# A change to a kernel

A Trainium2 kernel in raw Bass. Each change is traced through the code before it is run; then its result is given, and at the end why.

## The inputs

From the reference program:

~~~python
kernel_name = 'mk_xattn_seq_d2_seqx_r4_96f1b7'
~~~

The reference program's inputs, by name, type and shape:

~~~text
x: float32 [8, 256, 256]
ctx_1024: float32 [8, 256, 256]
L0_xattn_mmha_wq: float32 [256, 256]
L0_xattn_mmha_wq_b: float32 [256]
L0_xattn_mmha_wk: float32 [256, 256]
L0_xattn_mmha_wk_b: float32 [256]
L0_xattn_mmha_wv: float32 [256, 256]
L0_xattn_mmha_wv_b: float32 [256]
L0_xattn_mmha_wo: float32 [256, 256]
L0_xattn_mmha_wo_b: float32 [256]
L0_xattn_mha_wq: float32 [256, 256]
L0_xattn_mha_wq_b: float32 [256]
L0_xattn_mha_wk: float32 [256, 256]
L0_xattn_mha_wk_b: float32 [256]
L0_xattn_mha_wv: float32 [256, 256]
L0_xattn_mha_wv_b: float32 [256]
L0_xattn_mha_wo: float32 [256, 256]
L0_xattn_mha_wo_b: float32 [256]
L0_xattn_ln1_g: float32 [256]
L0_xattn_ln1_b: float32 [256]
L0_xattn_ln2_g: float32 [256]
L0_xattn_ln2_b: float32 [256]
L0_xattn_ln3_g: float32 [256]
L0_xattn_ln3_b: float32 [256]
L0_xattn_ffn_w1: float32 [256, 1024]
L0_xattn_ffn_b1: float32 [1024]
L0_xattn_ffn_w2: float32 [1024, 256]
L0_xattn_ffn_b2: float32 [256]
L1_xattn_sa_wq: float32 [256, 256]
L1_xattn_sa_bq: float32 [256]
L1_xattn_sa_wk: float32 [256, 256]
L1_xattn_sa_bk: float32 [256]
L1_xattn_sa_wv: float32 [256, 256]
L1_xattn_sa_bv: float32 [256]
L1_xattn_sa_wo: float32 [256, 256]
L1_xattn_sa_bo: float32 [256]
L1_xattn_ca_wq: float32 [256, 256]
L1_xattn_ca_bq: float32 [256]
L1_xattn_ca_wk: float32 [256, 256]
L1_xattn_ca_bk: float32 [256]
L1_xattn_ca_wv: float32 [256, 256]
L1_xattn_ca_bv: float32 [256]
L1_xattn_ca_wo: float32 [256, 256]
L1_xattn_ca_bo: float32 [256]
L1_xattn_ln1_g: float32 [256]
L1_xattn_ln1_b: float32 [256]
L1_xattn_ln2_g: float32 [256]
L1_xattn_ln2_b: float32 [256]
L1_xattn_ln3_g: float32 [256]
L1_xattn_ln3_b: float32 [256]
L1_xattn_router_w: float32 [256, 8]
L1_xattn_router_b: float32 [8]
L1_xattn_e_w1: float32 [8, 256, 1024]
L1_xattn_e_b1: float32 [8, 1024]
L1_xattn_e_w2: float32 [8, 1024, 256]
L1_xattn_e_b2: float32 [8, 256]
~~~

## The kernel

This version passes the check below. Parts that the changes do not touch are left out, as marked.

~~~python
from contextlib import ExitStack
import numpy as np
import concourse.bass as bass
from concourse import mybir
F32 = mybir.dt.float32
F32R = mybir.dt.float32r
BF16 = mybir.dt.bfloat16
U32 = mybir.dt.uint32
I32 = mybir.dt.int32
ALU = mybir.AluOpType
ACT = mybir.ActivationFunctionType
AX_X = mybir.AxisListType.X
P = 128
B, S, D = 8, 256, 256
H, DK = 16, 16
FF, E = 1024, 8
TILES = S // P
KC = D // P
FC = FF // P
HPC = H // KC
CALLS = 4
NCALL = CALLS * B
ALL_TILES = B * TILES
EPS = 1e-5
SCALE = DK ** -0.5
MASKED = -1e30
GROUP = 256
GT = GROUP // P
TOP = 2
REGION = 2 * B * S
EXPERT_TILES = REGION // GROUP
SLOT_TILES = (TOP * B * S + E * (GROUP - 1)) // GROUP
assert SLOT_TILES % 2 == 1
PAIRS = SLOT_TILES // 2
PLACES = SLOT_TILES + 2
X_TILES = E * EXPERT_TILES + 1
MORE = SLOT_TILES - E
TOKEN, EXPERT, SHARE = D, D + 1, D + 2
ROW = D + 3
SCATTERS = 16 * TOP * TILES
FILLED = 16 * E
FFN, FINAL = "ffn", "final"
PARTS = 3
Q_PART_OF_ROWS = (0, 0, 0, 1, 1, 2)
K_PART_OF_ROWS = (0, 1, 2, 0, 1, 0)
PRODUCT_ROWS = len(Q_PART_OF_ROWS) * DK
SHIFT_PARTS = 2
SCORE_ROWS = PRODUCT_ROWS + SHIFT_PARTS
CAUSAL = (True, False, True, False)
PRE, POST = (0, 1, FFN), (3, FINAL)
HALF = H // 2
CONTEXTS = 1
PROJECTIONS = ("k", "q", "v")
IN_HALVES = (1,)
WARM_ROWS, WARM_HALVES = 11, 5
WARM_NORM, WARM_EXPS = 10, 12
DRAIN = NCALL - 5
PROBS = 12
# ... lines 59 to 65 stand in the diff
                  "place": 1.0, "up": 3.8, "T": 2.8, "halve": 1.0, "split": 1.8, "ctx": 0.8},
       "gpsimd": {"mask": 1.3, "bias": 2.0, "ln": 1.8, "gain": 3.6, "q": 3.8, "k": 4.6, "scatter": 0.2},
       "sync": {"q": 5.4, "k": 4.5, "shift": 0, "store": 2.7, "fetch": 1.5, "context": 0}}
AT = {"later": 0.0, "pick": 65.9, "place": 68.9, "shares": (68.5, 71.0, 74.2, 83.3), "fill": 76.7, "ln": -10.4, "T": -5.8, "q": 0.4, "k": -0.5, "v": 6.4,
# ... lines 70 to 76 stand in the diff
CALL_OF_SLOT = "00000000111111112222222233333333"
ORDER = [(int(c), CALL_OF_SLOT[:n].count(c)) for n, c in enumerate(CALL_OF_SLOT)]
FFN_LATER = [0, 0, 0, 0.0, 0, 0.0, 0, 0]
def place_calls():
    return {call: n for n, call in enumerate(ORDER)}, {call: m for m, call in enumerate(call for call in ORDER if not CAUSAL[call[0]])}
CALL, CONTEXT = place_calls()
def by_three(lane, stage):
    return stage in POST and (stage != FINAL or lane < B - 1)
def plan_norm(at, lane, stage):
    return [(at, kind, lane, stage) for kind in (("ln", "scale", "gain") if by_three(lane, stage) else ("ln", "apply"))]
def plan_call(n):
    c, lane = ORDER[n]
    steps = [(AT[kind], kind, lane, c) for kind in ("T", "q", "k", "v", "bias", "shift", "turn", "out_T", "wo")]
    if c != 2:
        steps += plan_norm(AT["post_ln" if c in POST else "ln"], lane, c)
    if c in IN_HALVES:
        steps += [(AT["ctx"], "ctx", lane, c)]
    if not CAUSAL[c] and CONTEXT[c, lane] + CONTEXTS < 2 * B:
        steps += [(AT["context"], "context", lane, c)]
    for kind in ("max", "head", "mask") if CAUSAL[c] else ("max", "head"):
        pass_of = "max" if kind == "max" else "head"
        steps += [(AT[pass_of] + PACE[pass_of] * h, kind, lane, (c, h)) for h in range(H)]
    for half in range(2):
        steps += [(AT[f"weigh{half}"], kind, lane, (c, half)) for kind in ("weigh", "out")]
    if c == 1:
        later = FFN_LATER[lane]
        steps += plan_norm(AT["ffn_ln"] + later, lane, FFN) + [(AT["ffn_T"] + later, "T", lane, FFN), (AT["ffn_bias"] + later, "bias", lane, FFN)]
        steps += [(at + later, kind, lane, j) for kind in ("up", "down") for j, at in enumerate(AT[kind])]
    elif c == CALLS - 1:
        steps += plan_norm(AT["final_ln"], lane, FINAL) + [(AT["store"], "store", lane, FINAL)]
        later = AT["later"] * (B - 1 - lane)
        steps += [(AT[kind] + later, kind, lane, FINAL) for kind in ("final_T", "router", "pick", "rank", "place", "scatter")]
        steps += [(at + later, "share", lane, i) for i, at in enumerate(AT["shares"])]
        if lane in (B - 3, B - 2):
            steps += [(AT["fill"] + later, "fill", lane, FINAL)]
    if n == 1:
        steps = [(SECOND["ln" if kind == "apply" else kind] - SLOT if kind in SECOND or kind == "apply" else at, kind, lane, arg) for at, kind, lane, arg in steps]
    return [(n * SLOT + at, kind, lane, arg) for at, kind, lane, arg in steps]
def plan_fetches():
# ... lines 116 to 122 left out
    steps += [(at(c - 1, 1), "fetch", 0, ("bias", c)) for c in (2, 3)]
# ... lines 124 to 136 left out
    for _, kind, lane, arg in STEPS:
# ... lines 138 to 141 left out
USES = {"T": 1, "q": 1, "k": 1, "v": 1, "shift": 1, "turn": 2, "out_T": 1, "wo": 1, "up": 1, "down": 1, "final_T": 1, "router": 1, "rank": 1}
def count_work():
    uses, n = {}, 0
    for _, kind, lane, arg in STEPS:
# ... lines 146 to 154 left out
def build(nc, t, out):
    with ExitStack() as ctx:
# ... lines 157 to 160 left out
        ident = sb("ident", [P, P])
# ... lines 162 to 168 left out
        shared = (ident, minus_half, eps, w1, w2, w1_next, w2_next, b1_expert, tile_expert, tile_source)
        attention_part(nc, t, x_rows, slots_x, *shared)
        moe_part(nc, t, out, x_rows, slots_x, *shared)
def attention_part(nc, t, x_rows, slots_x, ident, minus_half, eps, w1, w2, w1_next, w2_next, b1_expert, tile_expert, tile_source):
    with ExitStack() as ctx:
# ... lines 174 to 179 left out
        def sem(name):
            return ctx.enter_context(nc.semaphore(name))
# ... lines 182 to 208 left out
        q_stack = ring(3, "q_stack", [P, H, S], BF16)
        k_stack = ring(3, "k_stack", [P, H, S], BF16)
        v = ring(3, "v", [P, TILES * H * VW + 2 * DK - VW])
# ... lines 212 to 218 left out
        u = sb("u", [P, H // 4, S])
        q_part = [sb(f"q_part{i}", [P, KC, S], BF16) for i in range(PARTS)]
        k_part = [sb(f"k_part{i}", [P, KC, S], BF16) for i in range(PARTS)]
        q_rest, k_rest = (sb(n, [P, KC, S]) for n in ("q_rest", "k_rest"))
        iota_e = sb("router_iota", [P, E])
        before = sb("before", [P, P], BF16)
        ones = sb("ones", [P, P], BF16)
# ... lines 226 to 251 left out
        neg_max = sb("neg_max", [P, TILES, H])
        neg_max_T = [sb(f"neg_max_T{i}", [H, S], BF16) for i in range(SHIFT_PARTS)]
        probs = ring(PROBS, "probs", [P, TILES * S])
        inv_sum = sb("inv_sum", [P, TILES, H])
# ... lines 256 to 265 left out
        consts = sem("consts")
# ... lines 267 to 284 left out
        gained = sem("gained")
        hT_high = sem("hT_high")
        hT_ready = sem("hT_ready")
        q_part_ready = [sem(f"q_part{i}_ready") for i in range(PARTS)]
        k_part_ready = [sem(f"k_part{i}_ready") for i in range(PARTS)]
        q_rest_ready = sem("q_rest_ready")
        k_rest_ready = sem("k_rest_ready")
        maxima_ready = sem("maxima_ready")
        v_ready = sem("v_ready")
        q_stacked = [sem(f"q_stacked{i}") for i in range(3)]
        k_stacked = [sem(f"k_stacked{i}") for i in range(3)]
        shift_T_ready = [sem(f"shift_T{i}_ready") for i in range(SHIFT_PARTS)]
        shift_stacked = [sem(f"shift_stacked{i}") for i in range(3)]
        s1_full = sem("s1_full")
        s1_free = sem("s1_free")
        s2_full = sem("s2_full")
        probs_ready = sem("probs_ready")
        masked = sem("masked")
        weighed = sem("weighed")
        u_ready = sem("u_ready")
        o_ready = sem("o_ready")
        oT_ready = sem("oT_ready")
        x_biased = sem("x_biased")
        x_ready = sem("x_ready")
        hidden_high = sem("hidden_high")
        hidden_ready = sem("hidden_ready")
        w_high = sem("w_high")
        w_low = sem("w_low")
        final_T_ready = sem("final_T_ready")
        both_ready = sem("both_ready")
        slots_ready = sem("slots_ready")
        scattered = sem("scattered")
        filled_rows = sem("filled_rows")
        counted = sem("counted")
        expert_loaded = sem("expert_loaded")
        gaps_ready = sem("gaps_ready")
        exps_ready = sem("exps_ready")
# ... lines 322 to 328 stand in the diff
            split = (FFN,) + IN_HALVES
            return sum(kind == "T" and s in split and PLACE["T", other, s] <= PLACE["T", lane, stage] for _, kind, other, s in STEPS)
        def context_halved(lane, c):
            return sum(kind == "ctx" and CONTEXT[s, other] <= CONTEXT[c, lane] for _, kind, other, s in STEPS)
        def split_of(c):
            return IN_HALVES.index(c) + 1
        def filled(kind, lane, arg, j=0):
            return WORK[kind, lane, arg, j][0] + 1
        def bank(kind, lane, arg, j=0):
            return work[WORK[kind, lane, arg, j][1]]
        def freed(kind, lane, arg, j=0):
            return work_free[WORK[kind, lane, arg, j][1]]
        def wait_past(engine, semaphore, count):
            if count > 0:
                engine.wait_ge(semaphore, count)
        def run(step, lag):
            own = [(when + lag.get(kind, 0), kind, lane, arg) for when, kind, lane, arg in STEPS if kind in step]
            for _, kind, lane, arg in sorted(own, key=lambda one: one[0]):
                step[kind](lane, arg)
        def norm_before(lane, stage):
            same = [(other, s) for _, kind, other, s in STEPS if kind == "ln" and use(s) == use(stage)]
            at = same.index((lane, stage))
            return same[at - 1] if at and by_three(*same[at - 1]) else None
        def wait_norm(engine, lane, stage):
            if by_three(lane, stage):
                engine.wait_ge(gained, nth("gain", lane, stage))
            else:
                engine.wait_ge(h_ready, nth("apply", lane, stage))
        def piece_of_weights(i):
            f = slice(2 * (i % 4), 2 * (i % 4) + 2)
            cols = slice(2 * P * (i % 4), 2 * P * (i % 4 + 1))
            return (w1[:, :, cols], w1_hi[:, :, cols], w1_lo[:, :, cols]) if i < 4 else (w2[:, f, :], w2_hi[:, f, :], w2_lo[:, f, :])
        def exps_done(n, hd):
            return n * H + hd + 1
        def probs_of(n, hd):
            return probs[(n * H + hd) % PROBS]
        STACKED = 16 * len(Q_PART_OF_ROWS)
        block = ctx.enter_context(nc.Block())
        @block.sync
        def _(sp):
# ... lines 369 to 384 left out
            def fetch(lane, what):
# ... lines 386 to 395 left out
                elif what == "router":
                    sp.dma_start(router_w[:], t["router_w"]).then_inc(loaded_router, 16)
                    sp.wait_ge(consts, 2)
                    sp.dma_start(slots_x[E * REGION:E * REGION + GROUP, :].rearrange("(p g) d -> p g d", g=GT), filler[:]).then_inc(filled_rows, 16)
                elif what == "expert":
                    sp.wait_ge(work_full, filled("down", B - 1, TILES - 1))
                    sp.dma_start(w1[:], t["expert_w1"][:, 0:KC, :]).then_inc(expert_loaded, 16)
                    sp.dma_start(w2[:], t["expert_w2"][:, 0:FC, :]).then_inc(expert_loaded, 16)
                    sp.dma_start(b1_expert[:, :, 0:FC], t["expert_b1"]).then_inc(expert_loaded, 16)
                elif what[0] == "second expert":
                    i, half = what[1], FC // 2
                    sp.dma_start(w1_next[:, i, :], t["expert_w1"][:, KC + i, :]).then_inc(expert_loaded, 16)
                    sp.dma_start(w2_next[:, i * half:(i + 1) * half, :], t["expert_w2"][:, FC + i * half:FC + (i + 1) * half, :]).then_inc(expert_loaded, 16)
                else:
                    part, c = what
                    if part == "bias":
                        sp.wait_ge(x_biased, nth("bias", B - 1, c - 2))
                        at = (3 + 2 * len(POST)) * D + E + (c - 2) * D
                        sp.dma_start(bo[c], t["row"][at:at + D].partition_broadcast(P)).then_inc(loaded_bo[c], 16)
                    else:
                        sp.wait_ge(work_full, filled("wo" if part == "o" else part, B - 1, c - 1))
                        load_weights(part, c)
            def next_context(lane, c):
                sp.wait_ge(work_full, filled("v", lane, c))
                load_context(CONTEXT[c, lane] + CONTEXTS)
            def stack_rows(stack, part, part_of_rows, i, done):
                for block, p in enumerate(part_of_rows):
                    if p == i:
                        sp.dma_start(stack[block * DK:(block + 1) * DK], part[i][:]).then_inc(done, 16)
            def stack_q(lane, c):
                n = CALL[c, lane]
                if n < ACT_STACKS:
                    return
                wait_past(sp, s2_full, (n - 2) * H)
                for i in range(PARTS):
                    sp.wait_ge(q_part_ready[i], nth("q", lane, c))
                    stack_rows(q_stack[n % 3], q_part, Q_PART_OF_ROWS, i, q_stacked[n % 3])
            def stack_k(lane, c):
                n = CALL[c, lane]
                wait_past(sp, s2_full, (n - 2) * H)
# ... lines 436 to 441 stand in the diff
                    sp.wait_ge(shift_T_ready[i], nth("shift", lane, c))
                    sp.dma_start(q_stack[buf][PRODUCT_ROWS + i:PRODUCT_ROWS + i + 1], neg_max_T[i][:]).then_inc(shift_stacked[buf], 16)
            def store(lane, _):
                wait_norm(sp, lane, FINAL)
                sp.dma_start(x_rows[0:P * ALL_TILES, :].rearrange("(p m) d -> p m d", p=P)[:, lane * TILES:(lane + 1) * TILES, :], x[lane]).then_inc(stored, 16)
            def fill(lane, _):
                later = lane == B - 2
                sp.wait_ge(counted, 2 if later else 1)
                if later:
                    sp.wait_ge(filled_rows, 16 + FILLED)
                for e in range(E):
                    at = sp.value_load(free_slot[int(later)][0:1, e:e + 1], min_val=0, max_val=E * REGION - 3 * GROUP)
                    if later:
                        sp.dma_start(slots_x[bass.ds(at, GROUP), :].rearrange("(p g) d -> p g d", g=GT), filler[:]).then_inc(filled_rows, 16)
                    else:
                        sp.dma_start(slots_x[bass.ds(at + GROUP, 2 * GROUP), :].rearrange("(r p g) d -> p r g d", r=2, g=GT), filler[:].unsqueeze(1).to_broadcast([P, 2, GT, ROW])).then_inc(filled_rows, 16)
            run({"fetch": fetch, "context": next_context, "q": stack_q, "k": stack_k, "shift": stack_shift, "store": store, "fill": fill}, LAG["sync"])
            sp.wait_ge(filled_rows, 16 + 2 * FILLED)
            sp.wait_ge(expert_loaded, 16 * 7)
            sp.wait_ge(stored, 16 * B)
            sp.wait_ge(scattered, SCATTERS * B)
        @block.gpsimd
        def _(pool):
            pool.memset(ident[:], 0.0)
            pool.memset(minus_half[:], -0.5)
            pool.memset(eps[:], EPS)
            pool.drain()
            pool.affine_select(out=ident[:], in_=ident[:], compare_op=ALU.not_equal, fill=1.0, base=0, pattern=[[-1, P]], channel_multiplier=1)
            pool.drain()
            pool.sem_inc(consts, 1)
            def inverse_root(lane, stage):
                k = use(stage)
                pool.wait_ge(var_ready, nth("ln", lane, stage))
                other = norm_before(lane, stage)
                if other:
                    pool.wait_ge(scaled, nth("scale", *other))
# ... lines 478 to 487 left out
            def gain_and_shift(lane, stage):
                pool.wait_ge(scaled, nth("scale", lane, stage))
                pool.sem_inc(gate, 1)
                pool.tensor_tensor(x[lane][:], x[lane][:], gain[stage].unsqueeze(1).to_broadcast([P, TILES, D]), ALU.mult)
                pool.drain()
                pool.tensor_tensor(x[lane][:], x[lane][:], shift[stage].unsqueeze(1).to_broadcast([P, TILES, D]), ALU.add).then_inc(gained, 1)
            def other_constants():
# ... lines 495 to 500 left out
                pool.memset(ones[:], 1.0)
# ... lines 502 to 508 left out
                pool.affine_select(out=before[:], in_=ones[:], compare_op=ALU.is_gt, fill=0.0, base=0, pattern=[[1, P]], channel_multiplier=-1)
                pool.affine_select(out=mask_qk[:, 1, :], in_=mask_qk[:, 1, :], compare_op=ALU.is_ge, fill=MASKED, base=0, pattern=[[-1, P]], channel_multiplier=1)
                pool.drain()
                pool.sem_inc(consts, 1)
            def add_bias(lane, stage):
# ... lines 514 to 517 left out
                pool.wait_ge(work_full, filled("T", lane, stage))
                pool.tensor_tensor(x[lane], x[lane], bo[stage].unsqueeze(1).to_broadcast([P, TILES, D]), ALU.add).then_inc(x_biased, 1)
# ... lines 520 to 545 left out
            run({"ln": lambda lane, stage: inverse_root(lane, stage) if (lane, stage) != (0, 0) else None, "gain": gain_and_shift, "bias": add_bias, "q": split_rest("q", q_rest, q_part, q_rest_ready, q_part_ready),
                 "k": split_rest("k", k_rest, k_part, k_rest_ready, k_part_ready), "mask": mask, "scatter": scatter}, LAG["gpsimd"])
        @block.tensor
        def _(pe):
            pe.wait_ge(consts, 1)
            def idle(turns, dst=pv):
                for _ in range(turns):
                    pe.transpose(dst[:, 0:P], ident[:], ident[:])
            def idle_at_end(lane, turns):
                if lane == B - 1:
                    pe.wait_ge(s1_free, NCALL * H)
                    idle(turns, s1[0])
            idle(WARM)
# ... lines 559 to 561 left out
            def transpose_rows(dst, src):
                for k in range(KC):
                    for i in range(TILES):
                        last = pe.transpose(dst[:, k * S + i * P:k * S + (i + 1) * P], src[:, i, k * P:(k + 1) * P], ident[:])
                return last
            def rows_T(lane, stage):
# ... lines 568 to 573 left out
                transpose_rows(take("T", lane, stage), src).then_inc(work_full, 1)
# ... lines 575 to 583 left out
            def wait_rows(lane, c):
                if c in IN_HALVES:
                    pe.wait_ge(hT_ready, halved(lane, c))
                else:
                    pe.wait_ge(hT_high, nth("T", lane, c))
            def wait_keys(lane, c):
                if CAUSAL[c]:
                    wait_rows(lane, c)
                elif c in IN_HALVES:
                    pe.wait_ge(cT_ready, context_halved(lane, c))
                else:
                    pe.wait_ge(context_in, 16 * (CONTEXT[c, lane] + 1))
            def project(kind, lane, c, halves, whole):
                dst = take(kind, lane, c)
                for half in range(KC):
                    cols = slice(half * P, (half + 1) * P)
                    for k in range(KC):
                        if c in IN_HALVES:
                            last = pair_products(dst[:, half * S:(half + 1) * S], [w[:, k, cols] for w in w_halves[kind]], [r[:, k, :] for r in halves], k == 0, k == KC - 1)
                        else:
                            last = pe.matmul(dst[:, half * S:(half + 1) * S], weights[kind][0][:, k, cols], whole[:, k, :], start=(k == 0), stop=(k == KC - 1))
                last.then_inc(work_full, 1)
            def project_q(lane, c):
                wait_weights("q", lane, c)
                wait_rows(lane, c)
                project("q", lane, c, (hT_hi, hT_lo), hT)
            def source_of_keys(lane, c):
                return ((hT_hi, hT_lo), hT) if CAUSAL[c] else ((cT_hi, cT_lo), cT)
            def project_k(lane, c):
                wait_weights("k", lane, c)
                wait_keys(lane, c)
                project("k", lane, c, *source_of_keys(lane, c))
            def project_v(lane, c):
                wait_weights("v", lane, c)
                wait_keys(lane, c)
                halves, whole = source_of_keys(lane, c)
                dst = take("v", lane, c)
                for i in range(TILES):
                    rows = slice(i * P, (i + 1) * P)
                    for k in range(KC):
                        if c in IN_HALVES:
                            last = pair_products(dst[:, i * D:(i + 1) * D], [r[:, k, rows] for r in halves], [w[:, k, :] for w in w_halves["v"]], k == 0, k == KC - 1)
                        else:
# ... lines 627 to 633 stand in the diff
                if n == 0 and hd == 0:
                    pe.wait_ge(consts, 2)
                if hd == 0:
                    pe.wait_ge(q_stacked[n % 3], STACKED * (n // 3 + 1))
                    pe.wait_ge(k_stacked[n % 3], STACKED * (n // 3 + 1))
                wait_past(pe, s1_free, n * H + hd + 1 - len(s1))
                dst = s1[hd % 2]
                q, k = q_stack[n % 3][0:PRODUCT_ROWS, hd, :], k_stack[n % 3][0:PRODUCT_ROWS, hd, :]
                if CAUSAL[c]:
                    pe.matmul(dst[:, 0:S], q[:, P:S], k, start=True, stop=True)
                    last = pe.matmul(dst[:, S:S + P], q[:, 0:P], k[:, 0:P], start=True, stop=True)
                else:
                    for qt in range(TILES):
                        last = pe.matmul(dst[:, qt * S:(qt + 1) * S], q[:, qt * P:(qt + 1) * P], k, start=True, stop=True)
                last.then_inc(s1_full, 1)
            def shift_T(lane, c):
                pe.wait_ge(maxima_ready, CALL[c, lane] + 1)
                dst = take("shift", lane, c)
                for qt in range(TILES):
                    last = pe.transpose(dst[0:H, qt * P:(qt + 1) * P], neg_max[:, qt, :], ident[:])
                last.then_inc(work_full, 1)
            def scores(lane, arg):
                c, hd = arg
                n = CALL[c, lane]
# ... lines 658 to 664 stand in the diff
                    pe.wait_ge(u_ready, weighed_so_far[0])
                    idle(WARM_EXPS)
                wait_past(pe, probs_ready, exps_done(n, hd - len(s2)))
                dst = s2[hd % 2]
                q, k = q_stack[n % 3][0:SCORE_ROWS, hd, :], k_stack[n % 3][0:SCORE_ROWS, hd, :]
                for kt in range(TILES):
                    q0 = kt * P if CAUSAL[c] else 0
                    last = pe.matmul(dst[:, kt * S:kt * S + S - q0], k[:, kt * P:(kt + 1) * P], q[:, q0:S], start=True, stop=True)
                last.then_inc(s2_full, 1)
            weighed_so_far = [0]
            def weigh_values(lane, arg):
                c, half = arg
                weighed_so_far[0] += 1
                n = CALL[c, lane]
                if half == 0:
                    pe.wait_ge(v_ready, nth("v", lane, c))
                wait_past(pe, u_ready, 2 * n + half)
                if CAUSAL[c]:
                    pe.wait_ge(masked, nth("mask", lane, (c, (half + 1) * HALF - 1)))
                else:
                    pe.wait_ge(probs_ready, exps_done(n, (half + 1) * HALF - 1))
                for g in range(HALF // 4):
                    for kt in range(TILES):
                        q0 = kt * P if CAUSAL[c] else 0
                        for j in range(4):
                            hd = half * HALF + 4 * g + j
                            last = pe.matmul(pv[32 * j:32 * j + 32, g * S + q0:(g + 1) * S], v[n % 3][:, (kt * H + hd) * VW:(kt * H + hd) * VW + 2 * DK],
                                             probs_of(n, hd)[:, kt * S:kt * S + S - q0], start=(kt == 0), stop=(kt == TILES - 1))
                last.then_inc(weighed, 1)
            def turn(lane, c):
                n = CALL[c, lane]
                if n == NCALL - 1:
                    idle_at_end(lane, WARM_TURN)
                pe.wait_ge(u_ready, 2 * n + 2)
                for qt in range(TILES):
                    dst = take("turn", lane, c, qt)
                    for g in range(H // 4):
                        last = pe.transpose(dst[:, g * P:(g + 1) * P], u[:, g, qt * P:(qt + 1) * P], ident[:])
# ... lines 703 to 719 left out
            def final_T(lane, stage):
                idle_at_end(lane, WARM_FINAL_T)
                dst = take("final_T", lane, stage)
                if 2 <= lane < B - 1:
                    idle(WARM_NORM, dst)
# ... lines 725 to 736 left out
            def rank(lane, stage):
# ... lines 738 to 740 left out
                for i in range(TILES + 1):
                    here = dst[:, i * E:(i + 1) * E]
                    for j in range(i):
                        last = pe.matmul(here, ones[:], both[:, j * E:(j + 1) * E], start=(j == 0), stop=(j == i - 1 and i == TILES))
# ... lines 745 to 764 left out
            run({"T": rows_T, "q": project_q, "k": project_k, "v": project_v, "max": scores_for_max,
# ... lines 766 to 769 left out
        def _(act):
            act.dma_start(columns[:], t["columns"]).then_inc(loaded_columns, 16)
            act.wait_ge(loaded_columns, 16)
            def rows_T(lane, stage):
                act.wait_ge(work_full, filled("T", lane, stage))
                src, (whole, hi) = bank("T", lane, stage), (hT_of[FFN], f_hi) if stage == FFN else (hT, hT_hi)
# ... lines 776 to 778 left out
                if stage != FFN and stage not in IN_HALVES:
                    for k in range(KC):
                        if stage in PRE:
                            last = act.activation(whole[:, k, :], src[:, k * S:(k + 1) * S], ACT.Identity, bias=pre_shift[stage][:, k:k + 1], scale=pre_gain[stage][:, k:k + 1])
                        else:
                            last = act.activation(whole[:, k, :], src[:, k * S:(k + 1) * S], ACT.Copy)
                    last.then_inc(freed("T", lane, stage), 1)
                    act.drain()
                    act.sem_inc(hT_high, 1)
                elif stage in PRE:
                    for k in range(KC):
                        last = act.activation(whole[:, k, :], src[:, k * S:(k + 1) * S], ACT.Identity, bias=pre_shift[stage][:, k:k + 1], scale=pre_gain[stage][:, k:k + 1])
                    last.then_inc(freed("T", lane, stage), 1)
                    act.drain()
                    act.activation(hi[:], whole[:], ACT.Copy).then_inc(hT_high, 1)
                else:
                    act.activation(hi[:].rearrange("p k s -> p (k s)"), src[:], ACT.Copy).then_inc(hT_high, 1)
            def split(_, arg):
                c, part = arg
                act.wait_ge(loaded_w[part], 16 * (c + 1))
                act.activation(w_hi[part][:], weights[part][0][:], ACT.Copy).then_inc(split_high, 1)
            def split_context(lane, c):
                act.wait_ge(context_in, 16 * (CONTEXT[c, lane] + 1))
                act.activation(cT_hi[:], cT[:], ACT.Copy).then_inc(context_high, 1)
            def scale(lane, stage):
                k = use(stage)
                act.wait_ge(rstd_ready, nth("ln", lane, stage))
                for i in range(TILES):
                    last = act.activation(x[lane][:, i, :], x[lane][:, i, :], ACT.Identity, scale=rstd[k][:, i:i + 1], bias=offset[k][:, i:i + 1])
                last.then_inc(scaled, 1)
            def final_T(lane, stage):
                act.wait_ge(work_full, filled("final_T", lane, stage))
                act.activation(hT_of[FINAL][:].rearrange("p k s -> p (k s)"), bank("final_T", lane, stage)[:], ACT.Copy).then_inc(final_T_ready, 1)
                act.drain()
                act.sem_inc(freed("final_T", lane, stage), 1)
            def first_part(kind, dst, bias, ready, stacked):
                def step(lane, c):
                    n = CALL[c, lane]
                    if n > 0:
                        act.wait_ge(stacked[(n - 1) % 3], STACKED * ((n - 1) // 3 + 1))
                    act.wait_ge(work_full, filled(kind, lane, c))
                    for half in range(KC):
# ... lines 821 to 836 stand in the diff
            def values(lane, c):
                if lane == 0 and c == 0:
                    act.wait_ge(consts, 2)
                act.wait_ge(work_full, filled("v", lane, c))
# ... lines 841 to 848 stand in the diff
                act.wait_ge(weighed, 2 * n + half + 1)
                act.activation(u[:, 2 * half:2 * half + 2, :].rearrange("p g s -> p (g s)"), pv[:], ACT.Copy).then_inc(u_ready, 1)
            def out_T(lane, c):
                act.wait_ge(work_full, filled("out_T", lane, c))
                for k in range(KC):
                    last = act.activation(oT[:, k, :], bank("out_T", lane, c)[:, k * S:(k + 1) * S], ACT.Identity, bias=bv[c][:, k:k + 1])
                last.then_inc(oT_ready, 1)
                act.drain()
                act.sem_inc(freed("out_T", lane, c), 1)
            def up(lane, j):
                if j == 0 and lane > 0:
                    act.wait_ge(work_full, filled("down", lane - 1, TILES - 1))
                act.wait_ge(work_full, filled("up", lane, j))
                for m in range(2):
                    f = 2 * j + m
                    act.activation(hidden[:, f, :], bank("up", lane, j)[:, m * S:(m + 1) * S], ACT.Relu, bias=b1[:, f:f + 1])
                act.drain()
                act.sem_inc(freed("up", lane, j), 1)
                act.activation(hidden_hi[:, 2 * j:2 * j + 2, :], hidden[:, 2 * j:2 * j + 2, :], ACT.Copy).then_inc(hidden_high, 1)
            def halve(_, i):
                if i == 0:
                    act.wait_ge(loaded_ffn, 16 * 2)
                w, hi, _ = piece_of_weights(i)
                act.activation(hi, w, ACT.Copy).then_inc(w_high, 1)
            def exps(lane, arg):
                c, hd = arg
                n = CALL[c, lane]
                width = S + P if CAUSAL[c] else TILES * S
                act.wait_ge(s2_full, n * H + hd + 1)
                if hd % HALF == PROBS % HALF:
                    wait_past(act, weighed, (n * H + hd - PROBS) // HALF + 1)
                act.activation(probs_of(n, hd)[:, 0:width], s2[hd % 2][:, 0:width], ACT.Exp, scale=SCALE).then_inc(probs_ready, 1)
            def share(lane, i):
                if i in (0, 2):
                    act.wait_ge(gaps_ready, 2 * lane + i // 2 + 1)
# ... lines 884 to 890 stand in the diff
        def _(dve):
            def norm(lane, stage):
                if stage == 0:
                    dve.wait_ge(x_in[lane], 16)
                if stage == FFN:
                    wait_past(dve, work_full, filled("T", lane - 1, FFN) if lane else 0)
                k = use(stage)
                other = norm_before(lane, stage)
                if other:
                    dve.wait_ge(rstd_ready, nth("ln", *other))
                for i in range(TILES):
                    dve.bn_stats(stats[k][:, i, :], x[lane][:, i, :])
                dve.drain()
                for i in range(TILES):
                    dve.bn_aggr(mean_var[k][:, i, :], stats[k][:, i, :])
                dve.drain()
                dve.sem_inc(var_ready, 1)
            o_read = [0]
            def take_o(reader):
                wait_past(dve, work_full, o_read[0])
                o_read[0] = reader
            def apply_norm(lane, stage):
                k = use(stage)
                if stage not in POST:
                    take_o(filled("T", lane, stage))
                if stage in POST:
                    for i in range(TILES):
                        dve.scalar_tensor_tensor(out=x[lane][:, i, :], in0=x[lane][:, i, :], scalar=mean_var[k][:, i, 0:1], in1=gain[stage], op0=ALU.subtract, op1=ALU.mult)
                    dve.drain()
                dve.wait_ge(rstd_ready, nth("ln", lane, stage))
                for i in range(TILES):
                    if stage in POST:
                        last = dve.scalar_tensor_tensor(out=x[lane][:, i, :], in0=x[lane][:, i, :], scalar=rstd[k][:, i:i + 1], in1=shift[stage], op0=ALU.mult, op1=ALU.add)
                    else:
                        last = dve.tensor_scalar(o[:, i, :], x[lane][:, i, :], mean_var[k][:, i, 0:1], rstd[k][:, i:i + 1], ALU.subtract, ALU.mult)
                last.then_inc(h_ready, 1)
                dve.drain()
            def rest(kind, first, dst, bias, first_ready, ready):
                def step(lane, c):
# ... lines 930 to 932 left out
                    for half in range(KC):
                        dve.scalar_tensor_tensor(out=dst[:, half, :], in0=bank(kind, lane, c)[:, half * S:(half + 1) * S], scalar=bias[c][:, half:half + 1],
# ... lines 935 to 939 left out
            def row_max(lane, arg):
                c, hd = arg
                n = CALL[c, lane]
                dve.wait_ge(s1_full, n * H + hd + 1)
# ... lines 944 to 949 left out
                if hd == H - 1:
                    dve.drain()
                    dve.sem_inc(maxima_ready, 1)
            def rest_of_shift(lane, c):
                dve.wait_ge(shift_T_ready[0], nth("shift", lane, c))
                dve.tensor_tensor(neg_max_T[1][:], bank("shift", lane, c)[0:H, 0:S], neg_max_T[0][:], ALU.subtract).then_inc(shift_T_ready[1], 1)
                dve.drain()
                dve.sem_inc(freed("shift", lane, c), 1)
            def normalise(lane, c):
                take_o(filled("out_T", lane, c))
                for qt in range(TILES):
# ... lines 961 to 964 left out
                    dve.tensor_tensor(o[:, qt, :].rearrange("p (h d) -> p h d", d=DK), src[:, :, 0:DK],
                                      inv_sum[:, qt, :].unsqueeze(2).to_broadcast([P, H, DK]), ALU.mult).then_inc(freed("turn", lane, c, qt), 1)
                dve.drain()
                dve.sem_inc(o_ready, 1)
            def attended(lane, c):
                dve.wait_ge(work_full, filled("wo", lane, c))
                dve.wait_ge(x_biased, nth("bias", lane, c))
                dve.tensor_tensor(x[lane], x[lane], bank("wo", lane, c)[:].rearrange("p (t d) -> p t d", t=TILES), ALU.add).then_inc(freed("wo", lane, c), 1)
                dve.drain()
            def fed_forward(lane, i):
                dve.wait_ge(work_full, filled("down", lane, i))
                dve.wait_ge(x_biased, nth("bias", lane, FFN))
# ... lines 977 to 983 left out
            def rest_of_rows(lane, stage):
                if stage != FFN and stage not in IN_HALVES:
                    return
                dve.wait_ge(hT_high, nth("T", lane, stage))
# ... lines 988 to 990 left out
                else:
                    src = bank("T", lane, stage)[:].rearrange("p (k s) -> p k s", k=KC)
                    dve.tensor_tensor(lo[:], src, hi[:].bitcast(F32), ALU.subtract).then_inc(hT_ready, 1)
                    dve.drain()
                    dve.sem_inc(freed("T", lane, stage), 1)
# ... lines 996 to 1007 left out
            def choose(lane, stage):
                dve.wait_ge(work_full, filled("router", lane, stage))
                src = bank("router", lane, stage)[:, 0:TILES * E].rearrange("p (t e) -> p t e", e=E)
                dve.tensor_tensor(logits[:], src, router_b.unsqueeze(1).to_broadcast([P, TILES, E]), ALU.add).then_inc(freed("router", lane, stage), 1)
# ... lines 1012 to 1015 left out
            def pick(lane, stage):
# ... lines 1017 to 1022 left out
                dve.tensor_tensor(chosen[:], iota_e[:].unsqueeze(1).unsqueeze(1).to_broadcast(wide), index[:, :, 0:TOP].rearrange("p t k -> p k t").unsqueeze(3).to_broadcast(wide), ALU.is_equal)
                dve.drain()
                dve.tensor_tensor(both[:].rearrange("p (t e) -> p t e", e=E), chosen[:, 0], chosen[:, 1], ALU.add).then_inc(both_ready, 1)
                dve.tensor_tensor(gap[:], ordered, top[:, :, 0:1].to_broadcast([P, TILES, E]), ALU.subtract).then_inc(gaps_ready, 1)
# ... lines 1027 to 1042 left out
            def tiles_of_experts():
# ... lines 1044 to 1058 left out
                then(dve.tensor_tensor(past[:], ends[at][:].unsqueeze(1).to_broadcast(shape), iota_s[:].unsqueeze(2).to_broadcast(shape), ALU.is_le))
                then(dve.tensor_reduce(passed[:], past[:], AX_X, ALU.add))
                then(dve.tensor_tensor(past[:], past[:], tiles_f[:].unsqueeze(1).to_broadcast(shape), ALU.mult))
# ... lines 1062 to 1066 left out
            def give_slots(lane, stage):
                dve.wait_ge(work_full, filled("rank", lane, stage))
                src = bank("rank", lane, stage)[:, 0:(TILES + 1) * E].rearrange("p (t e) -> p t e", e=E)
                dve.tensor_tensor(slot_e[:], src[:, 0:TILES, :], next_slot[:].unsqueeze(1).to_broadcast([P, TILES, E]), ALU.add)
# ... lines 1071 to 1074 left out
            def place(lane, stage):
                dve.tensor_tensor(slot_chosen[:], chosen[:], slot_e[:].unsqueeze(1).to_broadcast([P, TOP, TILES, E]), ALU.mult)
# ... lines 1077 to 1090 left out
            run({"ln": others(norm), "apply": others(apply_norm), "q": rest("q", q_part[0], q_rest, bq, q_part_ready[0], q_rest_ready), "k": rest("k", k_part[0], k_rest, bk, k_part_ready[0], k_rest_ready),
                 "max": row_max, "shift": rest_of_shift, "turn": normalise, "wo": attended, "T": rest_of_rows, "split": split, "ctx": split_context, "up": rest_of_hidden, "halve": halve, "down": fed_forward, "router": choose, "pick": pick, "rank": give_slots, "place": place, "share": share}, LAG["vector"])
            tiles_of_experts()
def moe_part(nc, t, out, x_rows, slots_x, ident, minus_half, eps, w1_first, w2_first, w1_next, w2_next, b1, tile_expert, tile_source):
    with ExitStack() as ctx:
# ... lines 1096 to 1099 left out
        def sem(name):
            return ctx.enter_context(nc.semaphore(name))
# ... lines 1102 to 1161 left out
        def _(sp):
# ... lines 1163 to 1170 left out
            def fetch_bias(e, i):
                sp.dma_start(b2_e[i][:].unsqueeze(1), t["expert_b2"][bass.ds(e, 1), :].partition_broadcast(P)).then_inc(b2_loaded[i], 16)
# ... lines 1173 to 1176 left out
            def fetch_first_bias(e, i):
                sp.dma_start(b1_e[i][:].unsqueeze(1), b1[:, bass.ds(e, 1), :]).then_inc(b1_loaded[i], 16)
# ... lines 1179 to 1236 left out
        def _(pool):
            def add_rows(n, i, nth):
# ... lines 1239 to 1241 left out
                pool.tensor_tensor(result[i][:], result[i][:], share[i][:].unsqueeze(2).to_broadcast([P, GT, D]), ALU.mult)
# ... lines 1243 to 1262 left out
            def inverse_root(pair):
                both = slice(pair * 2 * TILES, (pair + 1) * 2 * TILES)
                pool.wait_ge(var_ready, pair + 1)
                pool.tensor_tensor(rstd[:, both], var_eps[:, both], minus_half[:, 0:1].to_broadcast([P, 2 * TILES]), ALU.pow).then_inc(rstd_ready, 1)
            def gain_of(b):
                pool.wait_ge(normal_ready, b + 1)
                pool.tensor_tensor(z[b][:], z[b][:], gain[:].unsqueeze(1).to_broadcast([P, TILES, D]), ALU.mult).then_inc(gained, 1)
# ... lines 1270 to 1281 left out
        def _(pe):
            def turn(n, i, nth):
                pe.wait_ge(rows_loaded[i], 16 * nth)
                for k in range(KC):
                    for m in range(GT):
                        last = pe.transpose(turn_bank[i][:, k * GROUP + m * P:k * GROUP + (m + 1) * P], rows[i][:, m, k * P:(k + 1) * P], ident[:])
# ... lines 1288 to 1314 left out
            def idle(turns):
                for _ in range(turns):
                    pe.transpose(down_bank[1][:, 0:P], ident[:], ident[:])
            idle(WARM_ROWS)
            turn(0, 0, 1)
            idle(WARM_HALVES)
# ... lines 1321 to 1331 left out
        def _(act):
# ... lines 1333 to 1345 left out
            def step(n, i, nth, quarters=range(QUARTERS)):
                if quarters[0] == 0:
                    act.wait_ge(b1_loaded[i], 16 * nth)
                for q in quarters:
# ... lines 1350 to 1353 left out
                    for m in range(2):
                        f = 2 * q + m
                        last = act.activation(hidden[:, f, :], up_bank[q][:, m * GROUP:(m + 1) * GROUP], ACT.Gelu, bias=b1_e[i][:, f:f + 1])
# ... lines 1357 to 1372 left out
            for b in range(B):
                act.wait_ge(offset_ready, b // 2 + 1)
                for m in range(TILES):
                    at = b * TILES + m
                    last = act.activation(z[b][:, m, :], z[b][:, m, :], ACT.Identity, scale=rstd[:, at:at + 1], bias=offset[:, at:at + 1])
                last.then_inc(normal_ready, 1)
        @block.vector
        def _(dve):
# ... lines 1381 to 1404 left out
            def add_bias(n, i, nth):
# ... lines 1406 to 1408 left out
                dve.tensor_tensor(result[i][:], down_bank[i][:].rearrange("p (g d) -> p g d", g=GT), b2_e[i][:].unsqueeze(1).to_broadcast([P, GT, D]), ALU.add).then_inc(result_ready, 1)
# ... lines 1410 to 1449 left out
            def gain_of(b):
                dve.wait_ge(normal_ready, b + 1)
                dve.tensor_tensor(z[b][:], z[b][:], gain[:].unsqueeze(1).to_broadcast([P, TILES, D]), ALU.mult)
                dve.drain()
            def shift_of(b):
# ... lines 1455 to 1458 left out
                dve.tensor_tensor(z[b][:], z[b][:], shift[:].unsqueeze(1).to_broadcast([P, TILES, D]), ALU.add).then_inc(y_ready, 1)
# ... lines 1460 to 1473 left out
def packed(a):
# ... lines 1475 to 1478 left out
    def column(v):
        return v.reshape(-1, P).T
    def column_by_heads(v):
        return v.reshape(HPC, KC, DK).transpose(1, 2, 0).reshape(KC, P).T
# ... lines 1483 to 1513 left out
~~~

## The check

Each version is built for the chip and then run in the instruction-level simulator with its race detector on. The run must end, and the outputs must be finite and agree with the reference within bounds. A version can fail by a data race, a semaphore race, a deadlock, NaN or inf, wrong values, a read of memory that it has not written, or a refusal by the build. The simulator fills memory that was never written with NaN and refuses most reads of bytes that still belong to an earlier tile. The race detector takes semaphore waits and drains, with what follows from them, as order. Queue order serves between TensorE's matmuls and transposes, except in the row-tile case below; on another engine it does not order a compute instruction's write after an earlier compute instruction's read, whatever the distance. It also counts as data races, when nothing orders them, two engines on one PSUM bank and 32-partition quadrant, reads included; two matmuls from different row tiles of one tiling mode into one bank and quadrant; and two Pool instructions in which different Q7 cores both read or both write the same 16 partitions, the cores being counted from each operand's start partition. A wait on an engine's compute instruction covers its earlier compute instructions. Most reads of SBUF or PSUM bytes last written under another tensor's name are refused, padding included.

## Change 1, to the kernel above

~~~diff
--- before.py
+++ after.py
@@ -59,7 +59,7 @@
 VW = DK + 1
 WORK_BANKS = 3
 SLOT = 16
-WARM = 40
+WARM, WARM_NEXT = 31, 6
 WARM_HEAD, WARM_TURN, WARM_OUT_T, WARM_WO, WARM_FINAL_T, WARM_ROUTER, WARM_RANK, WARM_EXPERTS = 2, 5, 11, 7, 34, 5, 12, 75
 LAG = {"scalar": {"T": 0.3, "q": 1.4, "k": 0, "v": 1.9, "out_T": 0, "up": 0.9, "head": 0.6, "shift": 1.1, "final_T": 0.5, "out": 1.4, "scale": 2.8, "halve": 0.5},
        "vector": {"max": 0.5, "q": 2.1, "k": 1.9, "shift": 1.5, "wo": 2.4, "down": 0.3, "turn": 0.8, "ln": 0, "apply": 3.3, "router": 0.3, "rank": 1.3, "pick": 0.6,
@@ -70,7 +70,7 @@
       "bias": 12.8, "context": 8.9, "max": 14.8, "shift": 28.1, "head": 32.7, "weigh0": 43.9, "weigh1": 50.0, "turn": 52.4, "out_T": 54.8, "wo": 56.5,
       "ffn_ln": 59.1, "ffn_T": 63.2, "ffn_bias": 67.4, "up": (67.3, 69.2, 75.7, 76.5), "down": (81.4, 82.9), "final_ln": 59.0, "final_T": 64.6,
       "store": 63.1, "router": 65.6, "rank": 67.4, "scatter": 87.2, "post_ln": -15.4, "ctx": -3.9}
-SECOND = {"ln": -3.0, "T": 1.0, "q": 8.0, "k": 7.0, "v": 9.0}
+SECOND = {"ln": -3.0, "T": 6.9, "q": 8.0, "k": 7.0, "v": 9.0}
 ACT_STACKS = 2
 PACE = {"max": 0.77, "head": 1.06}
 FETCH = {"halves": 1.5, "apart": 2.3, "ffn": 3.7, "contexts": 1.4, "k": 0.9, "q": 1.9, "v": 9.0, "o": 59.5, "split": 8.0, "expert": 5.3}
@@ -322,7 +322,7 @@
         shares_ready = sem("shares_ready")
         gate = sem("scatter_gate")
         stored = sem("stored")
-        ones_made = sem("ones_made")
+        ones_stacked = [sem(f"ones_stacked{i}") for i in range(3)]
         def nth(kind, lane, arg):
             return PLACE[kind, lane, arg] + 1
         def halved(lane, stage):
@@ -436,6 +436,11 @@
                 for i in range(PARTS):
                     sp.wait_ge(k_part_ready[i], nth("k", lane, c))
                     stack_rows(k_stack[n % 3], k_part, K_PART_OF_ROWS, i, k_stacked[n % 3])
+                if n < len(k_stack):
+                    stack_ones(n)
+            def stack_ones(n):
+                sp.wait_ge(consts, 2)
+                sp.dma_start(k_stack[n][PRODUCT_ROWS:SCORE_ROWS].rearrange("p h (a s) -> p (h a) s", s=P), ones[0:SHIFT_PARTS, :].unsqueeze(1).to_broadcast([SHIFT_PARTS, H * TILES, P])).then_inc(ones_stacked[n], 16)
             def stack_shift(lane, c):
                 buf = CALL[c, lane] % 3
                 for i in range(SHIFT_PARTS):
@@ -627,7 +632,7 @@
                             last = pe.matmul(dst[:, i * D:(i + 1) * D], whole[:, k, rows], weights["v"][0][:, k, :], start=(k == 0), stop=(k == KC - 1))
                 last.then_inc(work_full, 1)
                 if lane == 1 and c == 0:
-                    idle(WARM)
+                    idle(WARM_NEXT)
             def scores_for_max(lane, arg):
                 c, hd = arg
                 n = CALL[c, lane]
@@ -658,7 +663,7 @@
                 if hd == 0:
                     pe.wait_ge(shift_stacked[n % 3], 16 * SHIFT_PARTS * (n // 3 + 1))
                     if n < len(k_stack):
-                        pe.wait_ge(ones_made, n + 1)
+                        pe.wait_ge(ones_stacked[n], 16)
                 if n == NCALL - 1:
                     idle_at_end(lane, WARM_HEAD)
                 if n >= DRAIN and hd == H - 2:
@@ -821,16 +826,14 @@
                         last = act.activation(dst[:, half, :], bank(kind, lane, c)[:, half * S:(half + 1) * S], ACT.Identity, bias=bias[c][:, half:half + 1])
                     last.then_inc(ready, 1)
                     if kind == "q" and n < ACT_STACKS:
-                        stack_q(n)
+                        stack_q(n, (0,) if n == 0 else range(PARTS))
                 return step
-            def stack_q(n):
-                for i in range(PARTS):
+            def stack_q(n, parts):
+                for i in parts:
                     act.wait_ge(q_part_ready[i], n + 1)
                     for block, p in enumerate(Q_PART_OF_ROWS):
                         if p == i:
                             act.dma_start(q_stack[n][block * DK:(block + 1) * DK], q_part[i][:]).then_inc(q_stacked[n], 16)
-            def ones_rows(i):
-                act.activation(k_stack[i][PRODUCT_ROWS:SCORE_ROWS].rearrange("p h s -> p (h s)"), ident[PRODUCT_ROWS:SCORE_ROWS, 0:1].to_broadcast([SHIFT_PARTS, H * S]), ACT.Identity, bias=1.0).then_inc(ones_made, 1)
             def shift_T(lane, c):
                 act.wait_ge(work_full, filled("shift", lane, c))
                 act.activation(neg_max_T[0][:], bank("shift", lane, c)[0:H, 0:S], ACT.Copy).then_inc(shift_T_ready[0], 1)
@@ -841,8 +844,8 @@
                 act.activation(v[CALL[c, lane] % 3][:, 0:TILES * H * VW].rearrange("p (t h d) -> p t h d", t=TILES, d=VW)[:, :, :, 0:DK], bank("v", lane, c)[:].rearrange("p (t h d) -> p t h d", t=TILES, d=DK), ACT.Copy).then_inc(freed("v", lane, c), 1)
                 act.drain()
                 act.sem_inc(v_ready, 1)
-                if c == 0 and lane < len(k_stack) - 1:
-                    ones_rows(lane + 1)
+                if lane == 0 and c == 0:
+                    stack_q(0, (1, 2))
             def copy_out(lane, arg):
                 c, half = arg
                 n = CALL[c, lane]
@@ -884,7 +887,6 @@
                     src = gap[:].rearrange("p t e -> p (t e)") if i == 0 else ratio[:]
                     act.activation(src, src, ACT.Exp).then_inc(exps_ready, 1)
             act.wait_ge(consts, 1)
-            ones_rows(0)
             run({"v": values, "T": rows_T, "q": first_part("q", q_part[0], bq, q_part_ready[0], q_stacked), "k": first_part("k", k_part[0], bk, k_part_ready[0], k_stacked),
                  "shift": shift_T, "head": exps, "out": copy_out, "out_T": out_T, "up": up, "halve": halve, "split": split, "ctx": split_context, "final_T": final_T, "scale": scale, "share": share}, LAG["scalar"])
         @block.vector
~~~

### Trace

1. The diff, hunk by hunk.
 - Constants: `WARM` 40 becomes 31 and `WARM_NEXT` = 6 is new. These are counts of idle transposes on TensorE.
 - `SECOND["T"]` goes from 1.0 to 6.9. This is the time key of step T for call n = 1 (lane 1, c = 0).
 - `ones_made` is replaced by `ones_stacked[0..2]`.
 - The sync engine's `stack_k` gains `stack_ones(n)` for n < 3. It is a DMA into `k_stack[n]` rows 96:98 from `ones[0:2]`.
 - `idle(WARM)` after v of lane 1 becomes `idle(WARM_NEXT)`.
 - `scores` waits on `ones_stacked[n]` >= 16.
 - ScalarE's `stack_q(n, parts)` takes part 0 only in call 0's q step. Parts 1 and 2 move to the end of `values(0, 0)`. The function `ones_rows` and its three calls go.

2. Idle counts. `idle(turns, dst=pv)` writes `dst[:, 0:P]` from `ident`. The PE waits `consts` >= 1 before the first. Fewer transposes to the same place add no access, and no semaphore counts them.

3. The ones DMA, shapes. PRODUCT_ROWS = 6·16 = 96 and SCORE_ROWS = 98. The destination is 2 partitions of [H, S] = [16, 256], viewed as [2, 32, 128]. The source is `ones[0:2, :]` broadcast to [2, 32, 128]. Both are BF16, so no cast is asked of an HWDGE DMA. Each has its partitions in dim 0, and a source may repeat. The operands are legal and the sizes agree.

4. The ones DMA, order. Who writes `ones`? Pool does `pool.memset(ones[:], 1.0)`, then a drain and `pool.sem_inc(consts, 1)`, which makes 2. `stack_ones` waits `consts` 2. Nothing printed writes `ones` again. Rows 96:98 of `k_stack[n]` are apart from the six 16-row blocks of `stack_rows`, which end at row 96. The reader is `scores`, which takes rows 0:98 and waits 16 on a semaphore fed by exactly one DMA, so only the full 16 passes. That semaphore has a single increment source, and the access closes.

5. Removed `ones_rows`. It carried no waits of its own. `ones_rows(0)` followed `act.wait_ge(consts, 1)`, which stays. The other two calls stood behind `act.sem_inc(v_ready, 1)`, which also stays.

6. Split `stack_q(0, ...)`. Part 0 has three blocks, part 1 two and part 2 one: 6 DMAs, 96 = STACKED. Part 0 goes out in the q step of call 0 (0.4 + 1.4 = 1.8). Parts 1 and 2 go out in `values(0, 0)` (6.4 + 1.9 = 8.3). Who waits on `q_stacked[0]` >= 96 on ScalarE? The q step of call 1 does, at 8.0 + 1.4 = 9.4, later than 8.3. The first max pass sits at 14.8 on the PE. No wait on that queue stands before its own issue. Pool's reuse of `q_part[1]` in call 1 depends on `split_rest`, whose waits are left out.

7. The new key for T. The last line of `plan_call` for n == 1 gives at = 6.9 − 16, and the return adds n·16, so T(1, 0) is at 6.9. Likewise k is 7.0, q 8.0 and v 9.0. In unlagged order T still precedes k. Does it on every engine?

8. ScalarE's order. `run` sorts by `when + lag.get(kind, 0)` with `LAG["scalar"]` = T 0.3, q 1.4, k 0, v 1.9.
 - T(1, 0): 6.9 + 0.3 = 7.2.
 - k(1, 0): 7.0 + 0 = 7.0.
 - v(0, 0): 8.3.
 - q(1, 0): 9.4.
 Before the change T(1, 0) was at 1.3, ahead of k. Now the k step of call 1 is emitted before the T step of call 1 on the ScalarE queue. Call 0 is at T −5.5 and k −0.5, in the right order. Call 2 is at T 32 − 5.8 + 0.3 = 26.5 and k 31.5, also right. Only call 1 is inverted.

9. Does the k step need anything that the T step brings? ScalarE's `first_part` for k(1, 0) does `act.wait_ge(stacked[(n - 1) % 3], ...)`, that is `k_stacked[0]` >= 96, met by call 0's stacking. Then it does `act.wait_ge(work_full, filled("k", 1, 0))`. That count is reached only when the PE finishes `project_k(1, 0)`.

10. PE's side. `project_k(1, 0)` runs `wait_keys`. Since CAUSAL[0] is True this is `wait_rows`, and c = 0 is not in IN_HALVES = (1,), so it is `pe.wait_ge(hT_high, nth("T", 1, 0))`. T(0, 0) has place 0 and T(1, 0) place 1, so the value is 2.

11. Who raises `hT_high`? Every printed increment is in ScalarE's `rows_T`. For stage 0 it is `act.drain()` then `act.sem_inc(hT_high, 1)`. T(0, 0) gives 1. The second comes from T(1, 0), queued on ScalarE behind k(1, 0). So ScalarE waits for the PE's k product, the PE waits for `hT_high` = 2, and that increment is behind ScalarE's wait.

12. Could another PE step fill `work_full` to the awaited count instead? `filled` is the running number of PE fills, and the PE queue runs in order. With k(1, 0) blocked no later fill is made, and the earlier ones stop one or more short of it. The PE's lag table is in lines left out, but moving the PE's steps cannot help. The k product needs `hT_high` 2 in any position. Lines 124 to 141, where STEPS is formed, are also unseen, but the printed `plan_call` gives the keys and `run` the sort.

13. Other engines at the same place. Pool's `add_bias` and VectorE's rest of k for call 1 only wait further on. Nothing there raises `hT_high`.

14. Weighing. The ones DMA and the split of `stack_q` close on their semaphores. The inversion of T and k on ScalarE in call 1 depends on no timing: 7.0 sorts before 7.2 every time. It is met in the second call, before any score of call 0 is made. The forecast is a circular wait: ScalarE at `work_full` for k(1, 0), PE at `hT_high` >= 2.

Verdict before the run: it deadlocks (chance of passing: 3 in 100).

### Result

The version deadlocked.

~~~text
DeadlockException: Deadlock detected!
simulate(): machine quiescent with 9 timeline(s) still parked — deadlock:
  Core 0: ACT waits for PE, PE waits for ACT.
  The program has branches, so an instruction said to be still to come may never run.
  Core 0: ACT is stuck at I-10401 (Activation, kernel.py:826): work_full (Sem126) is 5 and must be >= 6. PE I-2859 (Matmult, kernel.py:609) would add 1, but comes 4 instructions after I-2855, where PE is stuck; 362 more instructions would add to it.
  Core 0: PE is stuck at I-2855 (EventSemaphore, just before kernel.py:609): hT_high (Sem135) is 1 and must be >= 2. ACT I-10407 (Drain, just before kernel.py:844) would add 1, but comes 5 instructions after I-10401, where ACT is stuck; 38 more instructions would add to it.
  Core 0: PL is stuck at I-1208 (EventSemaphore, just before kernel.py:529): k_rest_ready (Sem144) is 1 and must be >= 2. DVE I-12837 (Drain, just before kernel.py:936) would add 1, but comes 2 instructions after I-12835, where DVE is stuck; 30 more instructions would add to it.
  Core 0: SP is stuck at I-73 (DMACopy, kernel.py:424): k_part0_ready (Sem140) is 1 and must be >= 2. ACT I-10402 (Activation, kernel.py:826) would add 1, but comes 1 instruction after I-10401, where ACT is stuck; 30 more instructions would add to it.
  Core 0: DVE is stuck at I-12835 (Ten
~~~

## Trying a fix

Steps 8 to 11 found it: ACT is stuck with `work_full` 5 of 6, PE with `hT_high` 1 of 2, and ACT I-10407 follows I-10401. The key 6.9 set it off; a key between 6.4 and 6.7 restores ACT's order and keeps T late.

~~~diff
--- before.py
+++ after.py
@@ -71,5 +71,5 @@
       "ffn_ln": 59.1, "ffn_T": 63.2, "ffn_bias": 67.4, "up": (67.3, 69.2, 75.7, 76.5), "down": (81.4, 82.9), "final_ln": 59.0, "final_T": 64.6,
       "store": 63.1, "router": 65.6, "rank": 67.4, "scatter": 87.2, "post_ln": -15.4, "ctx": -3.9}
-SECOND = {"ln": -3.0, "T": 6.9, "q": 8.0, "k": 7.0, "v": 9.0}
+SECOND = {"ln": -3.0, "T": 6.6, "q": 8.0, "k": 7.0, "v": 9.0}
 ACT_STACKS = 2
 PACE = {"max": 0.77, "head": 1.06}
~~~

ACT now has T(1, 0) at 6.9, ahead of k(1, 0) at 7.0, so `hT_high` reaches 2 before ACT waits for the k product. By its key T still follows v(0, 0) at 6.4, so the order of the fills likely stays as it was. The remaining risk is a race behind left-out waits, in the split `stack_q` or the ones DMA; their printed semaphores close, so this weighs little. Chance of passing: 90 in 100.

The patched version passed the check.

The pass confirms that T(1, 0) ahead of k(1, 0) on ScalarE ends the circular wait; the patched version was not run on a chip. The patch cures the fault by moving one planned time, with no added wait. It gives up 0.3 of T's later key. That the order of fills stays as in change 1 rests, as the try's "likely" says, on left-out lines; in the kernel above, T's key of 1.0 stood before v(0, 0) at 6.4. The ones DMA, the split `stack_q` and the idle counts passed together, so none is proven alone.

## Why change 1 failed

The rule comes from the code: `run` emits each engine's stream in the order of key plus that engine's lag, and each of the two waits needed a later instruction of the other engine. Before the change the T key of 1.0 protected these lines, with 1.3 before 7.0 on ScalarE. The Trainium skill's PSUM page calls ScalarE's queue strict FIFO, so a chip would hang too (not run).

The trace in hindsight. The forecast before the first run was right, and by the real cause. Step 8 decided it by adding ScalarE's lags to the new keys, and steps 9 to 11 closed the cycle; these steps hold.

Step 12 allowed that left-out lines form STEPS and hold the PE's steps; the deadlock settles that doubt. Step 6 left Pool's reuse of `q_part[1]` open because `split_rest` is not printed; only the pass of the patched version, which keeps the split stacking and the ones DMA, speaks for it.

To carry over. When a change moves a planned time in a kernel whose engines each sort their steps by time plus a per-kind lag, recompute the lagged keys on every engine and check that a producer step still sorts before any step on that engine that waits, through another engine, for its result.
